# A change to a kernel

A Trainium2 kernel in raw Bass. Each change is traced through the code before it is run; then its result is given, and at the end why.

## The inputs

From the reference program:

~~~python
kernel_name = 'mk_audio_tower_d1_tok_audfeat1024_r4_69e794'
~~~

The reference program's inputs, by name, type and shape:

~~~text
x: float32 [32, 750, 256]
L0_tok_h0: float32 [8]
L0_attn_Wk: float32 [256, 256]
L0_attn_Wr: float32 [256, 256]
L0_attn_Wo: float32 [256, 256]
L0_attn_time_decay: float32 [256]
L0_attn_time_first: float32 [256]
L0_ffn_router_w: float32 [256, 8]
L0_ffn_router_b: float32 [8]
L0_ffn_W1: float32 [8, 256, 1024]
L0_ffn_b1: float32 [8, 1024]
L0_ffn_W2: float32 [8, 1024, 256]
L0_ffn_b2: float32 [8, 256]
~~~

## The kernel

This version passes the check below. Parts that the changes do not touch are left out, as marked.

~~~python
from contextlib import ExitStack
import concourse.bass as bass
from concourse import mybir
ALU = mybir.AluOpType
ACT = mybir.ActivationFunctionType
F32 = mybir.dt.float32
F32R = mybir.dt.float32r
BF16 = mybir.dt.bfloat16
I32 = mybir.dt.int32
U32 = mybir.dt.uint32
AX = mybir.AxisListType
P = 128
B, T_IN, C = 32, 750, 256
# ... lines 14 to 19 left out
HC = C // P
SEQ = 2 * HC
TP = T + 1
REST = T - P
# ... lines 24 to 32 left out
PAIR_TOK = 2 * T
E, FF = 8, 1024
# ... lines 35 to 44 left out
ROW = C + 3
# ... lines 46 to 50 left out
WROW = 2 * FF + FC * C + FC
PIECE = (2 * FF + FC * C) // FC
W2AT, B1AT = 2 * FF, 2 * FF + FC * C
# ... lines 54 to 61 left out
SETUP = BAND1 + BAND2 + (K_FIRST * P + K_REST * REST) + R * C + LIST // P // FILL * LW + 3 * C
# ... lines 63 to 65 left out
class Pair:
    def __init__(self, q):
        self.q, self.s = q, q % 2
    def at(self, per_pair, more=0):
        return self.q * per_pair + more
    def slot_at(self, per_use, more=0):
        return self.q // 2 * per_use + more
# ... lines 73 to 77 left out
class Tables:
    def __init__(self, nc, ctx):
# ... lines 80 to 86 left out
        self.ident = sb("ident", [P, P])
        self.h = sb("h", [P, 3 * PAIRS, C])
# ... lines 89 to 92 left out
        with nc.sbuf_tensor("frames", [P, 4 * NKI * C], F32) as self.frames, nc.sbuf_tensor("setup", [P, SETUP], F32) as self.setup:
# ... lines 94 to 96 left out
        assert B1AT + 2 * HC * TS == 4 * NKI * C and B1AT <= SETUP
# ... lines 98 to 104 left out
        def sem(name):
            return ctx.enter_context(nc.semaphore(name))
        self.idx_ready = sem("idx_ready")
        self.listed = [sem("listed0"), sem("listed1")]
        self.rows_stored = [sem(f"rows_stored{s}") for s in range(XS)]
        self.placing, self.choice = sem("placing"), sem("choice")
        self.xt_done, self.xhi_done, self.xlo_done = sem("xt_done"), sem("xhi_done"), sem("xlo_done")
        self.whi_done, self.wlo_done = sem("whi_done"), sem("wlo_done")
        self.w_in, self.tid_in, self.x_in = ([sem(f"{n}{s}") for s in range(2)] for n in ("w_in", "tid_in", "x_in"))
# ... lines 114 to 137 left out
def rounds(body, drain):
    def pairs(i):
        return [Pair(i - lag) if 0 <= i - lag < PAIRS else None for lag in range(STEPS)]
# ... lines 141 to 144 left out
def tokens_to_experts(nc, x, taps, taps_down, wkT, wrT, woT, decay, first, rw, rb, ew, out, rows, lists, tables):
# ... lines 146 to 150 left out
    def sem(name):
        return ctx.enter_context(nc.semaphore(name))
    with ctx:
        wk, wr, wo = sb("wk", [P, HC, C]), sb("wr", [P, HC, C]), sb("wo", [P, HC, C])
# ... lines 155 to 160 left out
        for n in (BAND1, BAND2, K_FIRST * P, K_REST * REST, R * C, LIST // P // FILL * LW, 3 * C):
# ... lines 162 to 164 left out
        nobody, xn = nobody.bitcast(U32), xn.rearrange("p (t c) -> p t c", c=C)
        ident = tables.ident
        before, ones = sb("before", [P, P], BF16), sb("ones", [P, P], BF16)
# ... lines 168 to 174 left out
        st1, st2 = sb("st1", [P, 3, 6]), sb("st2", [P, 3, 6])
        mv1, mv2 = sb("mv1", [P, 3, 2]), sb("mv2", [P, 3, 2])
        lv1, rs1, nb1 = (sb(n, [P, 3]) for n in ("lv1", "rs1", "nb1"))
        lv2, rs2, nb2 = (sb(n, [P, 3]) for n in ("lv2", "rs2", "nb2"))
# ... lines 179 to 191 left out
        oT = sb("oT", [P, HC, PAIR_TOK])
        h1 = sb("h1", [P, 2, 3, C])
# ... lines 194 to 196 left out
            sb(n, [P, 3, E]) for n in ("lg", "eq", "cand", "oh1", "lg2", "cand2", "oh2", "place", "pl1", "pl2"))
        sel = sb("sel", [P, 3, E], BF16)
        m1, m2, i1, i2, dm, ed, ed1 = (sb(n, [P, 3]) for n in ("m1", "m2", "i1", "i2", "dm", "ed", "ed1"))
        slots = tables.slots
        reach_i, nth_i = sb("reach_i", [P, E, DEEP], I32), sb("nth_i", [P, AHEAD], I32)
        whole, behind = sb("whole", [P, E, DEEP]), sb("behind", [P, AHEAD, E, DEEP])
        at, group = sb("at", [P, AHEAD]), sb("group", [P, AHEAD])
        reg = sb("reg", [P, E])
        ej, part, found = tables.ej, tables.part, tables.found
        conv_ps, wo_ps, kr_ps = ps("conv_ps", 2), ps("wo_ps", 2), [ps("kr_ps0"), ps("kr_ps1")]
        tp_ps, cnt_ps = ps("tp_ps"), ps("cnt_ps")
        x2_ps = tp_ps[:, 0:3 * P], wo_ps[:, 512:512 + 3 * P]
        lg_ps = cnt_ps[:, 0:24].rearrange("p (t e) -> p t e", e=E)
        rank_ps, tot_ps = cnt_ps[:, 32:56], cnt_ps[:, 64:72]
        params, loaded = sem("params"), sem("loaded")
        iotas, consts, bands, filt_done, ready = sem("iotas"), sem("consts"), sem("bands"), sem("filt_done"), sem("ready")
        setup_act, pads = sem("setup_act"), sem("pads")
        seeded = sem("seeded")
        x_loaded = [sem("x_loaded0"), sem("x_loaded1")]
        h1_stored = [sem("h1_stored0"), sem("h1_stored1")]
# ... lines 217 to 223 stand in the diff
        diffs, clamped, exps, state = sem("diffs"), sem("clamped"), sem("exps"), sem("state")
        inv_ready, o_ready, wo_done = sem("inv_ready"), sem("o_ready"), sem("wo_done")
        xn2_ready, t2T_done, t2T_taken = sem("xn2_ready"), sem("t2T_done"), sem("t2T_taken")
        lg_done, gate_exp, rank_done = sem("lg_done"), sem("gate_exp"), sem("rank_done")
        choice, placing = tables.choice, tables.placing
        early = sem("early")
        xt_done, xhi_done, xlo_done = tables.xt_done, tables.xhi_done, tables.xlo_done
# ... lines 231 to 237 stand in the diff
        @block.sync
        def _(sp):
            for dst, src, step in ((band1, taps, 2), (band2, taps_down, 1)):
                sp.dma_start(dst[0:KM, :], bass.AP(src.tensor, src.offset, [[step, KM], [1, dst.shape[1]]])).then_inc(bands, 16)
            sp.dma_start(dec[:, :], decay).then_inc(params, 16)
            sp.dma_start(u[:, :], first).then_inc(params, 16)
            def load(q):
                if q.q >= 2:
                    sp.wait_ge(conv_done, q.at(1, -1))
                for b in range(2):
                    for lo, n in ((0, K_FIRST), (K_FIRST, K_REST)):
                        src = x[q.at(2, b), STARTS[lo]:STARTS[lo] + n * P, :].rearrange("(s p) c -> p s c", p=P)
                        sp.dma_start(xin[:, q.s, b, lo:lo + n], src).then_inc(x_loaded[q.s], 16)
            load(Pair(0))
            for dst, src in ((wk, wkT), (wr, wrT), (wo, woT), (rws, rw)):
                sp.dma_start(dst[:, :, :], src.rearrange("(k p) n -> p k n", p=P)).then_inc(loaded, 16)
            sp.dma_start(rbs[:, :], rb.rearrange("(a k) -> a k", a=1).partition_broadcast(P)).then_inc(loaded, 16)
            load(Pair(1))
            sp.wait_ge(pads, 2)
            for f in range(FILL):
                sp.dma_start(lists.rearrange("(f p n) a -> f p (n a)", p=P, f=FILL)[f], nobody[:, :]).then_inc(zeroed, 16)
            sp.dma_start(rows[NTOK:NTOK + 1, :], zrow[0:1, 0:ROW]).then_inc(zeroed, 16)
            sp.dma_start(out[NTOK:NTOK + TS, :].rearrange("(p r) c -> p (r c)", p=P),
                         zrow[:, :]).then_inc(zeroed, 16)
# ... lines 262 to 268 stand in the diff
                sp.wait_ge(placing, q.at(N_PLACE, 7))
                put(q, rows, xs[:, q.q % XS], rows_stored[q.q % XS])
            def body(p0, p1, p2, p3, p4):
                if p0.q + 2 < PAIRS:
                    load(Pair(p0.q + 2))
                if p2:
                    put_h1(p2)
                if p4:
                    put_rows(p4)
            def drain(p1, p2, p3, p4):
                if p4:
                    put_rows(p4)
                if p2:
                    put_h1(p2)
            rounds(body, drain)
            sp.wait_ge(zeroed, 16 * (FILL + 2))
            for s in range(2):
                sp.wait_ge(h1_stored[s], 16 * (PAIRS // 2))
        @block.gpsimd
        def _(pool):
            pool.iota(diag[:, :], [[1, P]], base=0, channel_multiplier=-1).then_inc(iotas, 1)
            pool.iota(eid_i[:, :], [[1, E]], base=0, channel_multiplier=0).then_inc(iotas, 1)
            pool.iota(reg_i[:, :], [[REG, E]], base=0, channel_multiplier=0).then_inc(iotas, 1)
            pool.iota(tok_i[:, :, :], [[PAIR_TOK, PAIRS], [P, 3]], base=0, channel_multiplier=1).then_inc(iotas, 1)
            pool.iota(tables.jcol_i[:, 0:NB], [[1, NB]], base=-AHEAD, channel_multiplier=0).then_inc(iotas, 1)
            pool.iota(tables.jcol_i[:, NB:NC], [[1, NC - NB]], base=0, channel_multiplier=0).then_inc(iotas, 1)
            pool.iota(tables.lim_i[:, :], [[TS, MAXT]], base=TS, channel_multiplier=0).then_inc(iotas, 1)
            pool.iota(tables.part_i[:, 0:R], [[1, R]], base=0, channel_multiplier=R).then_inc(iotas, 1)
            pool.iota(tables.part_i[:, R:R + 1], [[0, 1]], base=0, channel_multiplier=1).then_inc(iotas, 1)
            pool.iota(reach_i[:, :, :], [[REG, E], [TS, DEEP]], base=TS, channel_multiplier=0).then_inc(iotas, 1)
            pool.iota(nth_i[:, :], [[1, AHEAD]], base=0, channel_multiplier=0).then_inc(iotas, 1)
            pool.memset(zrow[:, :], 0.0).then_inc(pads, 1)
            pool.memset(nobody[:, :], NTOK).then_inc(pads, 1)
            pool.memset(c_eps[:, :], EPS).then_inc(pads, 1)
            pool.memset(es[:, 0, :, 0:1], 0.0).then_inc(pads, 1)
            pool.memset(es[:, 1, :, 0:1], 1.0).then_inc(pads, 1)
            pool.memset(c_one[:, :, :], 1.0).then_inc(pads, 1)
            pool.memset(c_before[:, :, :], BEFORE).then_inc(pads, 1)
            pool.wait_ge(pads, 7)
            def seeds(q):
                pool.wait_ge(kr_taken, q.at(4, 2))
                pool.tensor_tensor(kpad[:, q.s, :, 0:1], kpad[:, q.s, :, 1:2], c_before[:, :, :], ALU.add).then_inc(seeded, 1)
                pool.wait_ge(kr_taken, q.at(4, 4))
# ... lines 312 to 318 stand in the diff
                    pool.wait_ge(listed[s], 96 * len(range(s, KNOWN, 2)))
                fetch.tokens(t0)
                fetch.tokens(t1)
                h_read(2 * R * ROW + WROW)
                fetch.weights(t0)
            def first_rows(j, blocks):
                for s in range(XS):
                    pool.wait_ge(rows_stored[s], 16 * len(range(s, KNOWN, XS)))
                pool.wait_ge(tables.tid_in[j.s], 16)
                h_read(2 * R * ROW)
                fetch.rows(j, blocks, KNOWN * PAIR_TOK)
            def second_weights():
                h_read(2 * (R * ROW + WROW))
                fetch.weights(t1)
            def body(p0, p1, p2, p3, p4):
                if p1:
                    seeds(p1)
                if p4 and p4.q == KNOWN:
                    first_lists()
                if p4 and p4.q == KNOWN + 1:
                    first_rows(t0, range(0, 3))
                if p4 and p4.q == KNOWN + 2:
                    first_rows(t0, range(3, R))
                    first_rows(t1, range(0, 2))
                if p4 and p4.q == KNOWN + 3:
                    first_rows(t1, range(2, R))
                if p4:
                    fetch.scatter(p4)
            def drain(p1, p2, p3, p4):
                if p1:
                    seeds(p1)
                    second_weights()
                if p4.q < PAIRS - 1:
                    fetch.scatter(p4)
            pool.wait_ge(zeroed, 16 * (FILL + 2))
            pool.wait_ge(consts, 7)
            rounds(body, drain)
        @block.scalar
        def _(act):
            act.preload_act_table_set("natural_log_exp_and_others")
            act.wait_ge(params, 32)
            act.activation(nw[:, :], dec[:, :], ACT.Exp).then_inc(setup_act, 1)
            act.wait_ge(consts, 8)
            def hidden_in(q):
# ... lines 363 to 368 stand in the diff
                act.wait_ge(kr_done, q.at(4, j + 1))
                act.activation(dst, kr_ps[k][:, 0:PAIR_TOK].rearrange("p (b t) -> p b t", b=2), ACT.Copy).then_inc(kr_taken, 1)
            def root(q, stats, n, at, var, lv, rs, done):
                act.wait_ge(stats, q.at(n, at))
                act.activation(lv[:, :], var, ACT.Ln, bias=c_eps[:, 0:1]).then_inc(done, 1)
                act.wait_ge(done, q.at(2, 1))
                act.activation(rs[:, :], lv[:, :], ACT.Exp, scale=-0.5).then_inc(done, 1)
# ... lines 376 to 382 stand in the diff
                for t in range(3):
                    act.activation(xn[:, t, :], tile_of_h(q, t), ACT.Identity,
# ... lines 385 to 390 stand in the diff
                                   bias=nb2[:, t:t + 1], scale=rs2[:, t:t + 1]).then_inc(xn2_ready, 1)
            def xnT_in(q):
                act.wait_ge(kr_done, q.at(4))
                for k in range(HC):
                    act.wait_ge(t1_done, q.at(HC, k + 1))
                    act.activation(xnT[:, k, :], kr_ps[k][:, 0:PAIR_TOK], ACT.Copy).then_inc(t1_taken, 1)
            def x2T_in(q):
                act.wait_ge(lg_done, q.at(1))
                for k in range(HC):
                    act.wait_ge(t2T_done, q.at(HC, k + 1))
                    act.activation(x2T[:, k, :], x2_ps[k], ACT.Copy).then_inc(t2T_taken, 1)
            def gate(q):
                act.wait_ge(choice, q.at(N_CHOICE, 10))
                act.wait_ge(placing, q.at(N_PLACE))
                act.activation(ed[:, :], dm[:, :], ACT.Exp).then_inc(gate_exp, 1)
            def sigmoid_exp(q):
                act.wait_ge(kr_taken, q.at(4, 4))
                act.wait_ge(state, q.at(N_STATE))
                act.activation(er[:, :, :], v[:, q.s, :, 1:TP], ACT.Exp, scale=-1.0).then_inc(er_ready, 1)
            def decays(q):
                act.wait_ge(diffs, q.at(N_DIFF, 2))
# ... lines 412 to 416 left out
                act.wait_ge(state, q.at(N_STATE))
# ... lines 418 to 422 left out
            def log_sigmoid(q):
                act.wait_ge(state, q.at(N_STATE, 1))
                act.activation(lner[:, :, :], er[:, :, :], ACT.Ln).then_inc(inv_ready, 1)
            def log_divisor(q):
                act.wait_ge(state, q.at(N_STATE, 3))
                act.activation(lnd[:, :, :], den[:, :, :], ACT.Ln).then_inc(inv_ready, 1)
            def inverse(q):
                act.wait_ge(state, q.at(N_STATE, 5))
                act.wait_ge(o_ready, q.at(1))
                act.activation(inv[:, :, :], lsum[:, :, :], ACT.Exp, scale=-1.0).then_inc(inv_ready, 1)
            def first_weights(pieces):
                act.wait_ge(tables.w_in[0], 16)
                act.wait_ge(conv_done, PAIRS)
                for k in pieces:
                    act.activation(tables.whi0[:, k * PIECE:(k + 1) * PIECE], tables.raw[:, 0, k * PIECE:(k + 1) * PIECE], ACT.Copy).then_inc(whi_done, 1)
            def first_rows():
                for k in range(HC):
                    act.wait_ge(xt_done, k + 1)
                    act.activation(tables.xhi0[:, k, :], xt[k], ACT.Copy).then_inc(xhi_done, 1)
            def body(p0, p1, p2, p3, p4):
                hidden_in(p0)
                if p4:
                    gate(p4)
                if p1:
                    kr(p1, 0)
                if p3:
                    norm_2(p3)
                if p1:
                    kr(p1, 1)
                if p2:
                    inverse(p2)
                if p3:
                    x2T_in(p3)
                root_1(p0)
                if p1:
                    kr(p1, 2)
                    kr(p1, 3)
                norm_1(p0)
                if p1:
                    sigmoid_exp(p1)
                    decays(p1)
# ... lines 464 to 469 stand in the diff
                    root_2(p2)
            def drain(p1, p2, p3, p4):
                if p4:
                    gate(p4)
                if p1:
                    kr(p1, 0)
                if p3:
                    norm_2(p3)
                if p1:
                    kr(p1, 1)
                if p2:
                    inverse(p2)
                if p3:
                    x2T_in(p3)
                if p1:
                    kr(p1, 2)
                    kr(p1, 3)
                    sigmoid_exp(p1)
                    decays(p1)
# ... lines 489 to 498 stand in the diff
        @block.tensor
        def _(pe):
            pe.wait_ge(bands, 32)
            mats = []
            for s, start in enumerate(STARTS):
                o, n = (0, P) if s < K_FIRST else (P, REST)
                dst = conv_ps[:, s * P:(s + 1) * P] if s < K_FIRST else conv_ps[:, 512 + (s - K_FIRST) * REST:512 + (s - K_FIRST + 1) * REST]
                for q in range(NKM):
                    a = P + start - 2 * KM * q + LEFT
                    if 0 < a < BAND1 - P:
                        b = 2 * KM + 2 * o - KM * q
                        mats.append((dst, band1[0:KM, a:a + P], band2[0:KM, b:b + 2 * n:2], s))
            for i, (dst, lhs, rhs, s) in enumerate(mats):
                last = pe.matmul(dst, lhs, rhs, start=i == 0 or mats[i - 1][3] != s, stop=i == len(mats) - 1 or mats[i + 1][3] != s)
            last.then_inc(filt_done, 1)
            pe.wait_ge(ready, 2)
            pe.wait_ge(consts, 4)
            def transposes(src, dst, done, k):
                for t in range(3):
                    last = pe.transpose(dst[:, t * P:(t + 1) * P], src[:, t, k * P:(k + 1) * P], ident[:, :])
                last.then_inc(done, 1)
            def parts(b):
                low, high = ([(filt[:, s, o:o + REST], s) for s in HALVES[o // REST]] for o in (0, REST))
                return low, high, [(filt_rest[:, s, :], K_FIRST + s) for s in range(K_REST)]
            def conv(q):
                pe.wait_ge(x_loaded[q.s], q.slot_at(64, 64))
                pe.wait_ge(h_taken, q.at(1))
                thirds = [(b, part) for b in range(2) for part in parts(b)]
                for t in range(3):
                    for n in range(HALF_N):
                        for half, (b, part) in enumerate(thirds[2 * t:2 * t + 2]):
                            if n < len(part):
                                weights, block = part[n]
                                last = pe.matmul(conv_ps[half * REST:(half + 1) * REST, t * C:(t + 1) * C], weights, xin[:, q.s, b, block, :],
                                                 start=n == 0, stop=n == len(part) - 1)
# ... lines 534 to 545 stand in the diff
                pe.wait_ge(kr_taken, q.at(4, max(0, j - 1)))
                m = j % 2
                for k in range(HC):
                    last = pe.matmul(kr_ps[m][:, 0:PAIR_TOK], (wk, wr)[j // 2][:, k, m * P:(m + 1) * P], xnT[:, k, :],
                                     start=k == 0, stop=k == HC - 1)
                last.then_inc(kr_done, 1)
            def ranks(q):
                pe.wait_ge(placing, q.at(N_PLACE))
                pe.wait_ge(choice, q.at(N_CHOICE, N_CHOICE))
                flat = sel[:, :, :].rearrange("p t e -> p (t e)")
                pe.matmul(rank_ps[:, 2 * E:3 * E], ones[:, :], flat[:, 0:E], start=True, stop=False, skip_group_check=True)
                pe.matmul(rank_ps[:, E:3 * E], ones[:, :], flat[:, 0:2 * E], start=False, stop=False, skip_group_check=True)
                pe.matmul(rank_ps, before[:, :], flat, start=False, stop=True, skip_group_check=True)
                for t in range(3):
                    last = pe.matmul(tot_ps, ones[:, :], sel[:, t, :], start=t == 0, stop=t == 2)
                last.then_inc(rank_done, 1)
            def transpose_1(q):
                pe.wait_ge(xn_ready, q.at(3, 3))
                pe.wait_ge(kr_taken, q.at(4))
                for k in range(HC):
                    transposes(xn, kr_ps[k], t1_done, k)
            def transpose_2(q):
                pe.wait_ge(xn2_ready, q.at(3, 3))
                pe.wait_ge(t2T_taken, q.at(HC))
                for k in range(HC):
                    transposes(xs[:, q.q % XS], x2_ps[k], t2T_done, k)
            def first_rows():
                pe.wait_ge(h_taken, PAIRS)
                pe.wait_ge(tables.x_in[0], 16 * R)
                for k in range(HC):
                    for r in range(R):
                        last = pe.transpose(xt[k][:, r * P:(r + 1) * P], tables.xg[:, 0, r, k * P:(k + 1) * P], ident[:, :])
                    last.then_inc(xt_done, 1)
            def logits(q):
                pe.wait_ge(t2T_taken, q.at(HC, HC))
                if q.q:
                    pe.wait_ge(placing, q.at(N_PLACE, 2 - N_PLACE))
                for t in range(3):
                    for k in range(HC):
                        last = pe.matmul(cnt_ps[:, t * E:(t + 1) * E], x2T[:, k, t * P:(t + 1) * P], rws[:, k, :],
                                         start=k == 0, stop=k == HC - 1)
                last.then_inc(lg_done, 1)
            def body(p0, p1, p2, p3, p4):
                conv(p0)
                if p1:
                    if p1.q == 0:
                        pe.wait_ge(loaded, 16 * 5)
                    kr(p1, 0)
                if p4:
                    ranks(p4)
                if p1:
                    kr(p1, 1)
                    kr(p1, 2)
                if p3:
                    transpose_2(p3)
                if p1:
                    kr(p1, 3)
# ... lines 603 to 608 stand in the diff
                if p1:
                    kr(p1, 0)
                if p4:
                    ranks(p4)
                if p1:
                    kr(p1, 1)
                    kr(p1, 2)
                if p3:
                    transpose_2(p3)
                if p1:
                    kr(p1, 3)
# ... lines 620 to 625 stand in the diff
            rounds(body, drain)
        @block.vector
        def _(dve):
            dve.wait_ge(iotas, 4)
            dve.tensor_scalar(ident[:, :], diag[:, :], 0.0, None, ALU.is_equal).then_inc(consts, 1)
            dve.tensor_scalar(before[:, :], diag[:, :], 0.0, None, ALU.is_gt).then_inc(consts, 1)
            dve.memset(ones[:, :], 1.0).then_inc(consts, 1)
            dve.memset(wseq[:, :, :], 0.0).then_inc(consts, 1)
            dve.tensor_copy(eid[:, :], eid_i[:, :]).then_inc(consts, 1)
            dve.tensor_copy(ends[:, :], reg_i[:, :]).then_inc(consts, 1)
            dve.tensor_copy(tid[:, :, :, :], tok_i[:, :, :].unsqueeze(3).to_broadcast([P, PAIRS, 3, LW])).then_inc(consts, 1)
            dve.wait_ge(params, 32)
            dve.wait_ge(setup_act, 1)
            dve.tensor_scalar(w[:, :], nw[:, :], -1.0, None, ALU.mult).then_inc(consts, 1)
            dve.wait_ge(filt_done, 1)
            dve.tensor_copy(filt[:, :, :], conv_ps[:, 0:K_FIRST * P].rearrange("p (s t) -> p s t", t=P)).then_inc(ready, 1)
            rest = conv_ps[:, 512:512 + K_REST * REST].rearrange("p (s t) -> p s t", t=REST)
            dve.tensor_copy(filt_rest[:, :, :], rest).then_inc(ready, 1)
            dve.wait_ge(consts, 8)
            for k in range(HC):
                dve.tensor_scalar(wseq[:, 2 * k:2 * k + 2, :], wseq[:, 2 * k:2 * k + 2, :], w[:, k:k + 1], None, ALU.add).then_inc(consts, 1)
# ... lines 647 to 654 left out
            dve.wait_ge(consts, 16)
            dve.wait_ge(pads, 7)
            dve.wait_ge(loaded, 16 * 5)
            def flat(a):
                return a.rearrange("p a t -> p (a t)")
            def over_e(a):
                return a.unsqueeze(2).to_broadcast([P, 3, E])
            def over_t(a):
                return a.unsqueeze(1).to_broadcast([P, 3, E])
            def chosen(q, k):
                dve.wait_ge(choice, q.at(N_CHOICE, k))
            def placed(q, k):
                dve.wait_ge(placing, q.at(N_PLACE, k))
            def statistic_1(q, t):
                if t == 0:
                    dve.wait_ge(h_taken, q.at(1, 1))
                    dve.wait_ge(ln1, q.at(N_LN1))
                dve.bn_stats(st1[:, t, :], tile_of_h(q, t)).then_inc(ln1, 1)
            def mean_1(q, t):
                dve.wait_ge(ln1, q.at(N_LN1, t + 1))
# ... lines 675 to 684 stand in the diff
                dve.wait_ge(used, q.at(3))
                dve.scalar_tensor_tensor(out=nb[:, :], in0=mv[:, :, 0], scalar=-1.0, in1=rs[:, :], op0=ALU.mult, op1=ALU.mult).then_inc(done, 1)
            def shift_1(q):
                shift(q, mv1, rs1, nb1, rstd1, xn_ready, ln1)
            def shift_2(q):
                shift(q, mv2, rs2, nb2, rstd2, xn2_ready, ln2)
            def running_max(q):
                dve.wait_ge(kr_taken, q.at(4, 2))
                dve.wait_ge(seeded, q.at(2, 1))
                dve.wait_ge(diffs, q.at(N_DIFF))
                dve.tensor_tensor_scan(flat(pp[:, :, :]), flat(wseq[:, :, :]), flat(kpad[:, q.s]), NEG, ALU.add, ALU.max).then_inc(diffs, 1)
            def difference(q):
                dve.wait_ge(clamped, q.at(4))
                dve.wait_ge(exps, q.at(N_EXP))
                dve.wait_ge(diffs, q.at(N_DIFF, 1))
                dve.tensor_tensor(dl[:, :, :], kpad[:, q.s, :, 1:TP], pp[:, :, 0:T], ALU.subtract).then_inc(diffs, 1)
            def sigmoid_divisor(q):
                dve.wait_ge(er_ready, q.at(1, 1))
                dve.tensor_scalar(flat(er[:, :, :]), flat(er[:, :, :]), EMAX, 1.0, ALU.min, ALU.add).then_inc(state, 1)
            def weights_sum(q):
                dve.wait_ge(exps, q.at(N_EXP, 1))
                dve.tensor_tensor_scan(flat(sb_[:, :, :]), flat(e1s), flat(e2s), 0.0, ALU.mult, ALU.add).then_inc(state, 1)
            def divisor(q):
                dve.wait_ge(inv_ready, q.at(N_INV))
                dve.wait_ge(exps, q.at(N_EXP, N_EXP))
                dve.wait_ge(state, q.at(N_STATE, 2))
                dve.scalar_tensor_tensor(out=den[:, :, :], in0=ey[:, :, :], scalar=CAP, in1=sb_[:, :, 0:T],
                                         op0=ALU.min, op1=ALU.add).then_inc(state, 1)
            def value_now(q):
                dve.wait_ge(kr_taken, q.at(4, 4))
                dve.wait_ge(exps, q.at(N_EXP, N_EXP))
                dve.wait_ge(state, q.at(N_STATE))
                dve.scalar_tensor_tensor(out=t2[:, :, :], in0=ey[:, :, :], scalar=CAP, in1=v[:, q.s, :, 1:TP],
                                         op0=ALU.min, op1=ALU.mult).then_inc(state, 1)
            def log_sum(q):
                dve.wait_ge(inv_ready, q.at(N_INV, 2))
                dve.tensor_tensor(flat(lsum[:, :, :]), flat(lnd[:, :, :]), flat(lner[:, :, :]), ALU.add).then_inc(state, 1)
            def weighted(q):
                dve.wait_ge(exps, q.at(N_EXP, 1))
                dve.wait_ge(seeded, q.at(2, 2))
                dve.wait_ge(state, q.at(N_STATE))
                dve.tensor_tensor(flat(e2sv[:, :, :]), flat(e2s), flat(v[:, q.s]), ALU.mult).then_inc(state, 1)
            def weighted_sum(q):
                dve.wait_ge(state, q.at(N_STATE, 6))
                dve.tensor_tensor_scan(flat(sa[:, :, :]), flat(e1s), flat(e2sv[:, :, :]), 0.0, ALU.mult, ALU.add).then_inc(state, 1)
            def numerator(q):
                dve.wait_ge(state, q.at(N_STATE, 7))
                dve.wait_ge(o_ready, q.at(1))
                dve.tensor_tensor(num[:, :, :], t2[:, :, :], sa[:, :, 0:T], ALU.add).then_inc(state, 1)
            def output(q):
                dve.wait_ge(state, q.at(N_STATE, N_STATE))
# ... lines 736 to 746 stand in the diff
                dve.tensor_tensor(lg[:, :, :], lg_ps, over_t(rbs[:, :]), ALU.add).then_inc(choice, 1)
            def best(q):
                chosen(q, 1)
                dve.tensor_reduce(m1[:, :], lg[:, :, :], AX.X, ALU.max).then_inc(choice, 1)
            def is_best(q):
                chosen(q, 2)
                dve.tensor_tensor(eq[:, :, :], lg[:, :, :], over_e(m1[:, :]), ALU.is_equal).then_inc(choice, 1)
            def best_numbers(q):
                chosen(q, 3)
                dve.scalar_tensor_tensor(out=cand[:, :, :], in0=eq[:, :, :], scalar=-float(E), in1=over_t(eid[:, :]),
                                         op0=ALU.mult, op1=ALU.add).then_inc(choice, 1)
            def first_number(q):
                chosen(q, 4)
                dve.tensor_reduce(i1[:, :], cand[:, :, :], AX.X, ALU.min).then_inc(choice, 1)
            def is_first(q):
                chosen(q, 5)
                if q.q:
                    placed(q, 5 - N_PLACE)
                dve.tensor_tensor(oh1[:, :, :], cand[:, :, :], over_e(i1[:, :]), ALU.is_equal).then_inc(choice, 1)
            def other_logits(q):
# ... lines 767 to 777 left out
            def first_expert(q):
                dve.wait_ge(rows_stored[q.q % XS], q.q // XS * 16)
                dve.tensor_scalar(xs[:, q.q % XS, :, C + 2], i1[:, :], float(E), None, ALU.add).then_inc(choice, 1)
# ... lines 781 to 802 left out
            def whole_tiles():
                placed(Pair(KNOWN - 1), 2)
# ... lines 805 to 862 left out
            def first_gate(q):
                placed(q, 4)
                dve.reciprocal(xs[:, q.q % XS, :, C], ed1[:, :]).then_inc(placing, 1)
            def second_gate(q):
                placed(q, 6)
                dve.tensor_tensor(xs[:, q.q % XS, :, C + 1], ed[:, :], xs[:, q.q % XS, :, C], ALU.mult).then_inc(placing, 1)
# ... lines 869 to 876 left out
            def body(p0, p1, p2, p3, p4):
# ... lines 878 to 910 left out
                if p1:
                    running_max(p1)
                if p4 and p4.q == KNOWN - 1:
                    first_list_rows()
                    first_numbers()
                if p4:
                    second_places(p4)
                if p3:
                    lg_in(p3)
                if p1:
                    difference(p1)
                if p3:
                    best(p3)
                if p4:
                    gate_sum(p4)
                    first_places(p4)
                if p3:
                    is_best(p3)
                if p4:
                    first_gate(p4)
                if p1:
# ... lines 932 to 939 stand in the diff
                    first_number(p3)
                if p2:
                    statistic_2(p2, 0)
                if p3:
                    is_first(p3)
                if p2:
                    statistic_2(p2, 1)
                if p3:
                    other_logits(p3)
                if p2:
                    statistic_2(p2, 2)
                if p4:
                    first_slots(p4)
                if p3:
                    second(p3)
                if p4:
                    second_slots(p4)
                if p2:
                    mean_2(p2, 0)
                if p3:
# ... lines 960 to 982 left out
            def drain(p1, p2, p3, p4):
# ... lines 984 to 1015 left out
                    region()
                    first_weights(range(2, 3))
                if p3 and not p2:
                    first_weights(range(6, FC))
                    first_rows()
                if p3:
                    lg_in(p3)
                    best(p3)
                    is_best(p3)
                    best_numbers(p3)
                    first_number(p3)
                    is_first(p3)
                    other_logits(p3)
                    second(p3)
                    is_second_best(p3)
                    margin(p3)
                    first_expert(p3)
                    second_numbers(p3)
                    second_number(p3)
                    is_second(p3)
                    selected(p3)
# ... lines 1037 to 1043 stand in the diff
                        mean_2(p2, t)
                if p1:
                    weights_sum(p1)
                    divisor(p1)
                    value_now(p1)
                    log_sum(p1)
            rounds(body, drain)
class Tile:
    def __init__(self, n):
        self.n, self.s, self.i = n, n % 2, (n + 1) % 4
        self.r = SIZES[n] if self.exists() else R
        self.col = {R: 0, RH: NB}[self.r] + SIZES[:max(n, 0)].count(self.r)
    def number(self):
        return self.n
    def first(self):
        return self.n == 0
    def last(self):
        return self.n == NT - 1
    def nxt(self):
        return Tile(self.n + 1)
    def prev(self):
# ... lines 1065 to 1079 left out
    def at(self, per, more=0):
        return self.n * per + more
# ... lines 1082 to 1090 left out
def experts(nc, ew, b2, out, rows, lists, tables):
# ... lines 1092 to 1096 left out
    def sem(name):
        return ctx.enter_context(nc.semaphore(name))
    with ctx:
# ... lines 1100 to 1102 left out
        b1, b2s = sb("b1", [P, 2, FC]), sb("b2s", [P, 2, C])
# ... lines 1104 to 1107 left out
        ysum, yout = sb("ysum", [P, 2, R, C]), sb("yout", [P, 2, R, C])
# ... lines 1109 to 1113 left out
        idx_ready, w_in, tid_in, x_in, waits_over = tables.idx_ready, tables.w_in, tables.tid_in, tables.x_in, sem("waits_over")
        b2_in, y_sent = ([sem(f"{n}{s}") for s in range(2)] for n in ("b2_in", "y_sent"))
        xt_done, xhi_done, xlo_done = tables.xt_done, tables.xhi_done, tables.xlo_done
        whi_done, wlo_done, b1_done = tables.whi_done, tables.wlo_done, sem("b1_done")
        tab = sem("tab")
        hp_done, hid_done, hhi_done, hlo_done = sem("hp_done"), sem("hid_done"), sem("hhi_done"), sem("hlo_done")
        acc_done, y_taken, y_ready, marks = sem("acc_done"), sem("y_taken"), sem("y_ready"), sem("marks")
        N_MARK = 6
        ident, ends, region, onesE = tables.ident, tables.ends, tables.region, tables.ones[:, 0:E]
# ... lines 1123 to 1136 left out
        def acc_of(j, r):
            bank, half = (r, 0) if j.last() else (r // 2, r % 2)
            return acc[j.s][bank][:, half * C:(half + 1) * C]
        block = ctx.enter_context(nc.Block(no_gpsimd_drain=True))
        @block.gpsimd
        def _(pool):
# ... lines 1143 to 1151 left out
            def first():
                fetch.scatter(Pair(PAIRS - 1))
# ... lines 1154 to 1206 left out
        def _(act):
            def x_high(j, k):
                act.wait_ge(xt_done, j.at(HC, k + 1))
                act.activation(xhi[j.s][:, k, 0:j.r * P], xt[k][:, 0:j.r * P], ACT.Copy).then_inc(xhi_done, 1)
            def w_high(j, k):
# ... lines 1212 to 1214 left out
                act.activation(whi[j.s][:, a], raw[:, j.s, a], ACT.Copy).then_inc(whi_done, 1)
            def gated(j):
                act.wait_ge(marks, j.at(N_MARK, N_MARK))
                act.wait_ge(y_sent[j.s], j.rows_in_slot())
                for r in range(j.r):
                    act.wait_ge(y_taken, j.rows(r + 1))
                    act.activation(yout[:, j.s, r, :], ysum[:, j.s, r, :], ACT.Copy, scale=gate[:, j.i, r:r + 1]).then_inc(y_ready, 1)
# ... lines 1222 to 1248 left out
        def _(pe):
            def transposes(j):
                pe.wait_ge(x_in[j.s], j.rows_in_slot(j.r))
                pe.wait_ge(xlo_done, j.at(HC))
                for k in range(HC):
                    for r in range(j.r):
                        last = pe.transpose(xt[k][:, r * P:(r + 1) * P], xg[:, j.s, r, k * P:(k + 1) * P], ident[:, :])
                    last.then_inc(xt_done, 1)
            def up(j, c):
# ... lines 1258 to 1263 left out
                for k in range(HC):
                    at = k * FF + c * P
                    for w_, x_ in ((whi, xhi), (wlo, xhi), (whi, xlo)):
                        last = pe.matmul(hp[c % 2][:, 0:j.r * P], w_[j.s][:, at:at + P], x_[j.s][:, k, 0:j.r * P], start=n == 0, stop=n == 3 * HC - 1)
                        n += 1
                last.then_inc(hp_done, 1)
            def down(j, c):
                pe.wait_ge(hlo_done, j.at(FC, c + 1))
                pe.wait_ge(wlo_done, j.at(FC, 5 + c * C // PIECE))
                if c == 0 and j.prev().exists() and j.prev().prev().exists():
                    pe.wait_ge(y_taken, j.prev().rows())
                at = W2AT + c * C
                for r in range(j.r):
                    for n, (h_, w_) in enumerate(((hhi, whi), (hhi, wlo), (hlo, whi))):
                        last = pe.matmul(acc_of(j, r), h_[:, c % 4, r * P:(r + 1) * P], w_[j.s][:, at:at + C],
                                         start=c == 0 and n == 0 and (r % 2 == 0 or j.last()), stop=c == FC - 1 and n == 2 and (r % 2 == 1 or r == j.r - 1), skip_group_check=True)
                if c == FC - 1:
                    last.then_inc(acc_done, 1)
# ... lines 1282 to 1290 left out
            def down_last():
                pe.wait_ge(hlo_done, LAST.at(FC, FC))
                pe.wait_ge(wlo_done, LAST.at(FC, FC))
                for r in range(LAST.r):
                    for c in (FC - 2, FC - 1):
                        at = W2AT + c * C
                        for n, (h_, w_) in enumerate(((hhi, whi), (hhi, wlo), (hlo, whi))):
                            last = pe.matmul(acc_of(LAST, r), h_[:, c % 4, r * P:(r + 1) * P], w_[LAST.s][:, at:at + C],
                                             start=False, stop=c == FC - 1 and n == 2, skip_group_check=True)
                    last.then_inc(acc_done, 1)
# ... lines 1301 to 1303 left out
        def _(dve):
# ... lines 1305 to 1313 left out
            def mark(j):
# ... lines 1315 to 1323 left out
                dve.scalar_tensor_tensor(out=gA[:, m], in0=xg[:, j.s, m, C + 2], scalar=e_j, in1=xg[:, j.s, m, C],
                                         op0=ALU.is_equal, op1=ALU.mult).then_inc(marks, 1)
                dve.scalar_tensor_tensor(out=gB[:, m], in0=xg[:, j.s, m, C + 2], scalar=e_j, in1=xg[:, j.s, m, C + 1],
# ... lines 1327 to 1551 left out
def kernel(x, L0_tok_h0, L0_attn_Wk, L0_attn_Wr, L0_attn_Wo, L0_attn_time_decay, L0_attn_time_first,
# ... lines 1553 to 1559 left out
    w2 = arr(L0_ffn_W2).reshape(E, FC, P, C).transpose(0, 2, 1, 3).reshape(E, P, FC * C)
# ... lines 1561 to 1575 left out
    out = nc.dram_tensor("out_rows", (NTOK + TS, C), F32, kind="ExternalOutput").ap()
    audio_tower(nc, **args, out=out)
    r = run_bass_kernel_spmd(nc, [arrays], core_ids=[0])
    return r.results[0]["out_rows"][0:NTOK].reshape(B, T, C)
~~~

## The check

Each version is built for the chip and then run in the instruction-level simulator with its race detector on. The run must end, and the outputs must be finite and agree with the reference within bounds. A version can fail by a data race, a semaphore race, a deadlock, NaN or inf, wrong values, a read of memory that it has not written, or a refusal by the build. The simulator fills memory that was never written with NaN and refuses most reads of bytes that still belong to an earlier tile. The race detector takes semaphore waits and drains, with what follows from them, as order. Queue order serves between TensorE's matmuls and transposes, except in the row-tile case below; on another engine it does not order a compute instruction's write after an earlier compute instruction's read, whatever the distance. It also counts as data races, when nothing orders them, two engines on one PSUM bank and 32-partition quadrant, reads included; two matmuls from different row tiles of one tiling mode into one bank and quadrant; and two Pool instructions in which different Q7 cores both read or both write the same 16 partitions, the cores being counted from each operand's start partition. A wait on an engine's compute instruction covers its earlier compute instructions. Most reads of SBUF or PSUM bytes last written under another tensor's name are refused, padding included.

## Change 1, to the kernel above

~~~diff
--- before.py
+++ after.py
@@ -217,7 +217,7 @@
         rows_stored, listed = tables.rows_stored, tables.listed
         zeroed = sem("zeroed")
         conv_done, h_taken = sem("conv_done"), sem("h_taken")
-        ln1, ln2 = sem("ln1"), sem("ln2")
+        ln1, ln2, h1_in = sem("ln1"), sem("ln2"), sem("h1_in")
         rstd1, rstd2 = sem("rstd1"), sem("rstd2")
         xn_ready, t1_done, t1_taken = sem("xn_ready"), sem("t1_done"), sem("t1_taken")
         kr_done, kr_taken, er_ready = sem("kr_done"), sem("kr_taken"), sem("er_ready")
@@ -231,7 +231,7 @@
         whi_done, wlo_done = tables.whi_done, tables.wlo_done
         t0 = Tile(0)
         xt = [conv_ps[:, 512 * k:512 * k + TS] for k in range(HC)]
-        N_LN1, N_LN2, N_DIFF, N_EXP, N_STATE, N_INV, N_CHOICE = 7, 8, 2, 3, 8, 3, 15
+        N_LN1, N_LN2, N_DIFF, N_EXP, N_STATE, N_INV, N_CHOICE = 7, 7, 2, 3, 8, 3, 15
         def tile_of_h(q, t):
             return h[:, q.at(3, t), :]
         block = ctx.enter_context(nc.Block(no_gpsimd_drain=True))
@@ -262,7 +262,7 @@
             def put(q, dst, src, done):
                 sp.dma_start(dst[q.at(PAIR_TOK):q.at(PAIR_TOK, PAIR_TOK), :].rearrange("(t p) c -> p t c", p=P), src).then_inc(done, 16)
             def put_h1(q):
-                sp.wait_ge(ln2, q.at(N_LN2, 1))
+                sp.wait_ge(h1_in, q.at(1, 1))
                 put(q, out, h1[:, q.s], h1_stored[q.s])
             def put_rows(q):
                 sp.wait_ge(choice, q.at(N_CHOICE, 11))
@@ -312,7 +312,7 @@
                 pool.tensor_tensor(v[:, q.s, :, 0:1], v[:, q.s, :, 1:2], c_one[:, :, :], ALU.mult).then_inc(seeded, 1)
             fetch, t1 = Fetch(pool, tables, ew, rows, lists), t0.nxt()
             def h_read(words):
-                pool.wait_ge(ln2, Pair((words - 1) // (3 * C)).at(N_LN2, 1))
+                pool.wait_ge(wo_done, Pair((words - 1) // (3 * C)).at(1, 1))
             def first_lists():
                 pool.wait_ge(tables.idx_ready, AHEAD)
                 for s in range(2):
@@ -363,6 +363,10 @@
                 act.wait_ge(conv_done, q.at(1, 1))
                 act.activation(h[:, q.at(3):q.at(3, 3), :], conv_ps[:, 0:3 * C].rearrange("p (t c) -> p t c", c=C),
                                ACT.Copy).then_inc(h_taken, 1)
+            def h1_from(q):
+                act.wait_ge(ln2, q.at(N_LN2, 3))
+                act.wait_ge(h1_stored[q.s], q.slot_at(16))
+                act.activation(h1[:, q.s], wo_ps[:, 0:3 * C].rearrange("p (t c) -> p t c", c=C), ACT.Copy).then_inc(h1_in, 1)
             def kr(q, j):
                 k = j % 2
                 dst = (kpad[:, q.s, 2 * k:2 * k + 2, 1:TP], v[:, q.s, 2 * k:2 * k + 2, 1:TP])[j // 2]
@@ -376,7 +380,7 @@
             def root_1(q):
                 root(q, ln1, N_LN1, 6, mv1[:, :, 1], lv1, rs1, rstd1)
             def root_2(q):
-                root(q, ln2, N_LN2, 7, mv2[:, :, 1], lv2, rs2, rstd2)
+                root(q, ln2, N_LN2, 6, mv2[:, :, 1], lv2, rs2, rstd2)
             def norm_1(q):
                 act.wait_ge(ln1, q.at(N_LN1, N_LN1))
                 act.wait_ge(t1_done, q.at(HC))
@@ -385,6 +389,7 @@
                                    bias=nb1[:, t:t + 1], scale=rs1[:, t:t + 1]).then_inc(xn_ready, 1)
             def norm_2(q):
                 act.wait_ge(ln2, q.at(N_LN2, N_LN2))
+                act.wait_ge(h1_in, q.at(1, 1))
                 act.wait_ge(rows_stored[q.q % XS], q.q // XS * 16)
                 for t in range(3):
                     act.activation(xs[:, q.q % XS, t, 0:C], h1[:, q.s, t, :], ACT.Identity,
@@ -464,6 +469,8 @@
                     now(p1)
                     log_sigmoid(p1)
                 xnT_in(p0)
+                if p2:
+                    h1_from(p2)
                 if p1:
                     log_divisor(p1)
                 if p2:
@@ -489,10 +496,13 @@
                     now(p1)
                     log_sigmoid(p1)
                     first_weights(range(0, 3))
-                    log_divisor(p1)
                 if p2 and not p1:
                     first_weights(range(3, FC))
                     first_rows()
+                if p2:
+                    h1_from(p2)
+                if p1:
+                    log_divisor(p1)
                 if p2:
                     root_2(p2)
             rounds(body, drain)
@@ -534,12 +544,17 @@
                 last.then_inc(conv_done, 1)
             def project(q):
                 pe.wait_ge(o_ready, q.at(1, 1))
-                pe.wait_ge(ln2, q.at(N_LN2))
-                pe.wait_ge(t2T_taken, q.at(HC))
                 for t in range(3):
                     for k in range(HC):
-                        last = pe.matmul(wo_ps[:, t * C:(t + 1) * C], oT[:, k, t * P:(t + 1) * P], wo[:, k, :], start=k == 0, stop=k == HC - 1)
+                        last = pe.matmul(wo_ps[:, t * C:(t + 1) * C], oT[:, k, t * P:(t + 1) * P], wo[:, k, :], start=False, stop=k == HC - 1,
+                                         skip_group_check=True)
                 last.then_inc(wo_done, 1)
+            def carry(q):
+                pe.wait_ge(h1_in, q.at(1))
+                pe.wait_ge(t2T_taken, q.at(HC))
+                pe.wait_ge(h_taken, q.at(1, 1))
+                for t in range(3):
+                    pe.matmul(wo_ps[:, t * C:(t + 1) * C], ident[:, :], tile_of_h(q, t), start=t != 1, stop=False, skip_group_check=True)
             def kr(q, j):
                 if j == 0:
                     pe.wait_ge(t1_taken, q.at(HC, HC))
@@ -603,6 +618,7 @@
                 if p3:
                     logits(p3)
                 if p2:
+                    carry(p2)
                     project(p2)
                 transpose_1(p0)
             def drain(p1, p2, p3, p4):
@@ -620,6 +636,7 @@
                 if p3:
                     logits(p3)
                 if p2:
+                    carry(p2)
                     project(p2)
                 if p1:
                     first_rows()
@@ -675,10 +692,11 @@
                 dve.bn_aggr(mv1[:, t, :], st1[:, t, :]).then_inc(ln1, 1)
             def statistic_2(q, t):
                 if t == 0:
-                    dve.wait_ge(ln2, q.at(N_LN2, 1))
-                dve.bn_stats(st2[:, t, :], h1[:, q.s, t, :]).then_inc(ln2, 1)
+                    dve.wait_ge(wo_done, q.at(1, 1))
+                    dve.wait_ge(ln2, q.at(N_LN2))
+                dve.bn_stats(st2[:, t, :], wo_ps[:, t * C:(t + 1) * C]).then_inc(ln2, 1)
             def mean_2(q, t):
-                dve.wait_ge(ln2, q.at(N_LN2, t + 2))
+                dve.wait_ge(ln2, q.at(N_LN2, t + 1))
                 dve.bn_aggr(mv2[:, t, :], st2[:, t, :]).then_inc(ln2, 1)
             def shift(q, mv, rs, nb, roots, used, done):
                 dve.wait_ge(roots, q.at(2, 2))
@@ -736,11 +754,6 @@
                 dve.wait_ge(inv_ready, q.at(N_INV, N_INV))
                 dve.wait_ge(wo_done, q.at(1))
                 dve.tensor_tensor(flat(oT[:, :, :]), flat(num[:, :, :]), flat(inv[:, :, :]), ALU.mult).then_inc(o_ready, 1)
-            def residual(q):
-                dve.wait_ge(wo_done, q.at(1, 1))
-                dve.wait_ge(h1_stored[q.s], q.slot_at(16))
-                dve.tensor_tensor(h1[:, q.s], wo_ps[:, 0:3 * C].rearrange("p (t c) -> p t c", c=C),
-                                  h[:, q.at(3):q.at(3, 3), :], ALU.add).then_inc(ln2, 1)
             def lg_in(q):
                 dve.wait_ge(lg_done, q.at(1, 1))
                 chosen(q, 0)
@@ -932,8 +945,6 @@
                     sigmoid_divisor(p1)
                 if p3:
                     best_numbers(p3)
-                if p2:
-                    residual(p2)
                 if p4:
                     second_gate(p4)
                 if p3:
@@ -1037,7 +1048,6 @@
                 if p2 and not p1:
                     first_weights(range(3, 6))
                 if p2:
-                    residual(p2)
                     for t in range(3):
                         statistic_2(p2, t)
                     for t in range(3):
~~~

### Trace

**Step 1. The hunks in order.**
- New semaphore `h1_in`.
- `N_LN2` goes from 8 to 7.
- SP `put_h1` waits on `h1_in`.
- Pool `h_read` waits on `wo_done` instead of `ln2`.
- ACT gains `h1_from`, which reads `wo_ps[:, 0:768]` and writes `h1[:, q.s]`.
- `root_2` waits at 6.
- `norm_2` also waits on `h1_in`.
- ACT body and drain place `h1_from(p2)` before `log_divisor(p1)`.
- PE `project` loses two waits and takes `start=False`. The new `carry` writes h into `wo_ps` through `ident`, and both order lists call it.
- DVE `statistic_2` reads `wo_ps`, and the `mean_2` waits shift by one.
- `residual` and both its calls go.

**Step 2. Bank layout and written bits.** `wo_ps` has 2 banks. Columns 0:256 (t=0) and 256:512 (t=1) lie in bank 0, and 512:768 (t=2) in bank 1. `x2_ps[1]` is `wo_ps[:, 512:896]`, also bank 1. Does `start=t != 1` leave stale bits? At t=0 start clears all 512 columns of bank 0 on all four quadrants, then overwrites 0:256. At t=1 the bits are clear, so start=False overwrites. At t=2 start clears bank 1, including whatever `transpose_2` set. The Trainium skill's PSUM page describes this clearing of the whole bank and the overwrite on clear bits. `project` then adds with start=False for k=0 and 1, and nothing on PE stands between `carry(p2)` and `project(p2)`. The result is h + o·wo, the sum `residual` formed. Both sets of calls carry `skip_group_check=True`.

**Step 3. Operands of `carry`.** `ident` is [P, P], already used in fp32 transposes, and `h` is [P, 48, C]. The output is 128 × 256 inside one bank. `out = ident.T @ h` gives h, with token partitions preserved. `ident` is ready by `pe.wait_ge(consts, 4)`, and h by `pe.wait_ge(h_taken, q.at(1, 1))`, which follows `hidden_in(q)`.

**Step 4. Can `carry(q)` overwrite data still being read?** The readers of the previous contents are DVE `statistic_2(q-1)` and ACT `h1_from(q-1)`. `carry` waits `h1_in >= q`, and `h1_from(q-1)` itself waited `ln2 >= 7(q-1)+3`, all three statistics. The third reader is ACT `x2T_in(q-1)` on bank 1, in the same iteration. `t2T_taken >= 2q` covers it. For q=0 both waits are 0 and there are no earlier readers. For q=7 they are 7 and 14, and for q=15 they are 15 and 30, all reached by earlier work.

**Step 5. Can `transpose_2(q)` hit bank 1 early?** It waits `xn2_ready >= 3q+3`. That is made by `norm_2(q)`, which waits `h1_in >= q+1`. So statistics and copy of pair q are finished before bank 1 is written, and queue order serves against the PE's own earlier writes.

**Step 6. Do ACT and DVE share a bank at one time?** DVE statistics start after `wo_done >= q+1`, so after `carry(q)` and thus after `x2T_in(q-1)`. `h1_from(q)` starts after `ln2 >= 7q+3`. `mean_2` reads only `st2` in SBUF, so DVE has no remaining read of `wo_ps` then. `lg_in` reads `cnt_ps`, another bank.

**Step 7. `ln2` counts.** The increments per pair are 3 statistics, 3 means and 1 shift, which is 7. `mean_2(q,t)` waits 7q+t+1, its own statistic. `root_2` waits 7q+6, all means. `norm_2` waits 7q+7, the shift. `statistic_2(q,0)` waits 7q, so `st2` is free. For q=0: 0, 1, 6, 7; for q=15: 105, 106, 111, 112. They agree.

**Step 8. `h1` slot reuse.** Removed with `residual`: waits on `wo_done` (now in `statistic_2`) and on `h1_stored` (now in `h1_from`). `q.slot_at(16)` at q=2 is 16, the store of pair 0; at q=15 it is 112, seven stores of slot 1. Is ACT's own read in `norm_2(q-2)` ordered before the write by `h1_from(q)`? The queue gives no such order. However `norm_2(q-2)` increments `xn2_ready`, `transpose_2(q-2)` waits for it, and ACT `x2T_in(q-2)` waits `t2T_done` before `h1_from(q)`. That chain closes it. `put_h1` and `norm_2(q)` both wait `h1_in >= q+1` before reading, and all of `h1[:, q.s]` is written.

**Step 9. Pool overwriting h.** With R=4, ROW=259, WROW=4104, `h_read` for rows plus one weight slot asks pair 6175//768 = 8; rows alone ask 2071//768 = 2; two weight slots ask 10279//768 = 13. `wo_done >= 9` covers `project(8)` and the earlier `carry(8)`, the last reader of h for that pair. `statistic_1` and `norm_1` precede it through `ln1`, `xn_ready`, the transposes, kr, and `o_ready`. Pair 9 onward occupies words from 6912 up, beyond the write. `wo_done` comes no later than the old `ln2` increment, so Pool gains no new blockage.

**Step 10. A cycle in the body?** In iteration i, ACT `h1_from(p2)` needs DVE statistics, these need `project(p2)`, that needs `output(p2)`, and that needs `inverse(p2)`, earlier on ACT. PE work before `project` needs `kr_taken`, `xn2_ready` and `t2T_taken`, all from ACT entries above `h1_from`. DVE items printed before the statistics wait on `er_ready`, `clamped` and `exps` of the previous pair, `gate_exp` and `lg_done`, none produced below `h1_from`. `transpose_1(p0)` follows `project` and feeds `xnT_in(p0)`, which needs `project(p2)` but not `h1_from(p2)`. `log_divisor(p1)` feeds only `log_sum(p1)`. Its body placement is in left-out lines.

**Step 11. The drain.** DVE runs statistics and means before `divisor(p1)` and `log_sum(p1)`, while ACT runs `h1_from(p2)`, then `log_divisor(p1)`, which waits for `divisor`. The orders match. When p1 is gone, ACT finishes `first_weights(range(3, FC))` and `first_rows` first. PE `first_rows` was issued one drain step earlier, so `xt_done` does not depend on `h1_from`. On SP, `put_rows` now sits behind a later `put_h1` in the body. `norm_2` and `first_expert` need stores of pair q-XS; if XS is at least 2 those are issued in earlier iterations. The value of XS is in left-out lines. The final waits on `h1_stored` remain 128 each.

**Step 12. Legality of moved reads.** `bn_stats` takes one PSUM input of 256 fp32. ACT reads three 256-column runs across two banks, the shape `hidden_in` takes from `conv_ps`. Outputs lie in SBUF. No buffer is added, only one semaphore.

**Step 13. Weighing.** No fault survives. The riskiest access is `carry` at t=2 into bank 1, shared with the logits transposes and three readers; `pe.wait_ge(h1_in, q.at(1))` and `pe.wait_ge(t2T_taken, q.at(HC))` close it. What remains uncertain is the left-out order of DVE work. The forecast is a pass.

Verdict before the run: it passes the check (chance of passing: 88 in 100).

### Result

The version passed the check. It also gave the right result on a Trainium2 chip.

## Why change 1 passed

A near version failed with a data race:

~~~text
PsumBankConflict: PSUM bank conflict (core 0): Activation READ(wo_ps) and the earlier DVE READ(wo_ps) both use PSUM bank 2, partitions 0-31, and nothing orders them: the earlier instruction is DVE instruction #55 and engine Activation is only synchronized with DVE instructions through #53.
Prior Instruction I-3075 : DVE BNStats out=[dt.float32@st2_set+6:[[18, 128], [1, 6]]] in=[dt.float32@wo_ps_set+256:[[1024, 128], [1, 256]]]  update:S[ln2]++1
Current Instruction I-777 : ACT Activation wait:S[h1_stored0]>=0 out=[dt.float32@h1_set:[[1536, 128], [1, 768]]] in=[dt.float32@wo_ps_set:[[1024, 128], [1, 768]], 0, 1, 0] func=ActivationFunctionType.Copy  update:S[h1_in]++1
~~~

From that version to this one:

~~~diff
--- before.py
+++ after.py
@@ -365,5 +365,5 @@
                                ACT.Copy).then_inc(h_taken, 1)
             def h1_from(q):
-                act.wait_ge(wo_done, q.at(1, 1))
+                act.wait_ge(ln2, q.at(N_LN2, 3))
                 act.wait_ge(h1_stored[q.s], q.slot_at(16))
                 act.activation(h1[:, q.s], wo_ps[:, 0:3 * C].rearrange("p (t c) -> p t c", c=C), ACT.Copy).then_inc(h1_in, 1)
@@ -497,11 +497,11 @@
                     log_sigmoid(p1)
                     first_weights(range(0, 3))
-                if p2:
-                    h1_from(p2)
-                if p1:
-                    log_divisor(p1)
                 if p2 and not p1:
                     first_weights(range(3, FC))
                     first_rows()
+                if p2:
+                    h1_from(p2)
+                if p1:
+                    log_divisor(p1)
                 if p2:
                     root_2(p2)
@@ -552,6 +552,4 @@
             def carry(q):
                 pe.wait_ge(h1_in, q.at(1))
-                if q.q:
-                    pe.wait_ge(ln2, q.at(N_LN2, 3 - N_LN2))
                 pe.wait_ge(t2T_taken, q.at(HC))
                 pe.wait_ge(h_taken, q.at(1, 1))
~~~

The tightest place is `wo_ps` once `project` is done. DVE `statistic_2` and ACT `h1_from` both read it, and in the near version both become ready on `wo_done`. The deciding rule is on the PSUM skill page and in the message: two engines in one bank and quadrant collide, reads included.

The near version let `h1_from` start on `act.wait_ge(wo_done, q.at(1, 1))`. Its message names that pair. DVE #55 is a BNStats on `wo_ps` at +256 (t=1), and ACT's Copy covers 768 columns while synchronized only through DVE #53. The `h1_stored0` wait of 0 marks pair 0.

Here `act.wait_ge(ln2, q.at(N_LN2, 3))` holds the copy until all three statistics of the pair are counted. It also makes `h1_in` cover those reads, so `carry` can drop its own `ln2` wait and keep `pe.wait_ge(h1_in, q.at(1))`.

The new wait makes ACT depend on DVE. In the drain, DVE runs `first_weights(range(3, 6))` before the statistics. That body is left out and likely needs ACT's `whi_done`. Placing ACT's `first_weights(range(3, FC))` ahead of `h1_from` avoids a likely cycle (not run).

The trace in hindsight. The forecast was right. Step 6 decided it with `ln2 >= 7q+3`; step 4 carries the same wait through `h1_in` to `carry`.

Step 10 is false if its "wait on `er_ready`, `clamped` and `exps` of the previous pair" covers `er_ready`: `sigmoid_divisor` waits `q.at(1, 1)`, the current pair's increment. `sigmoid_exp(p1)` stands above `h1_from` on ACT, so the conclusion holds.

Step 11 notes that ACT's weight pieces come first, but not that DVE `first_weights(range(3, 6))` precedes the statistics, which likely makes that order necessary. Step 9 takes R=4 from left-out lines; its quotients 8, 2 and 13 follow from it. Step 11's XS and step 10's placement of `log_divisor`'s partner were open; the pass settles both for the simulator, and the chip gave the right result.

To carry over. When a change gives a PSUM tile a second reader on another engine, check for a wait between the two readers, since a shared wait on the producer leaves them free to collide. Then check both engines' issue orders, drain included, for a cycle through the new wait.
